# A change to a kernel

A Trainium2 kernel in raw Bass. Each change is traced through the code before it is run; then its result is given, and at the end why.

## The inputs

From the reference program:

~~~python
kernel_name = 'mk_seq_preln_d1_jaxref_r4_629980'
_drawn_inputs = setup_inputs
def setup_inputs(seed: int=0):
    np.random.seed(seed)
    _w = jnp.asarray
    def _L0_attn_setup():
        import jax, jax.numpy as jnp
        import numpy as np
        HID = 512
        HEADS = 16
        HD = HID // HEADS
        EPS = 1e-06
        def _heads(x, b, s):
            return x.reshape(b, s, HEADS, HD).transpose(0, 2, 1, 3)
        key = jax.random.key(seed)
        ks = jax.random.split(key, 9)
        s = 1.0 / np.sqrt(HID)
        return {'hidden_states': jax.random.normal(ks[0], (4, 1024, HID), jnp.float32), 'q_w': jax.random.normal(ks[1], (HID, HID), jnp.float32) * s, 'q_b': jnp.zeros((HID,), jnp.float32), 'k_w': jax.random.normal(ks[2], (HID, HID), jnp.float32) * s, 'k_b': jnp.zeros((HID,), jnp.float32), 'v_w': jax.random.normal(ks[3], (HID, HID), jnp.float32) * s, 'v_b': jnp.zeros((HID,), jnp.float32), 'o_w': jax.random.normal(ks[4], (HID, HID), jnp.float32) * s, 'o_b': jnp.zeros((HID,), jnp.float32)}
    _L0_attn_in = _L0_attn_setup()
    def _L0_ffn_setup():
        import math
        import jax, jax.numpy as jnp
        import numpy as np
        NUM_EXPERTS = 8
        TOP_K = 2
        CAP_FACTOR = 1.25
        D_MODEL = 512
        D_HIDDEN = 2048
        B, S = (4, 512)
        key = jax.random.key(seed)
        ks = jax.random.split(key, 6)
        x = jax.random.normal(ks[0], (B, S, D_MODEL), dtype=jnp.float32)
        gating_w = jax.random.normal(ks[1], (D_MODEL, NUM_EXPERTS), dtype=jnp.float32) * (1.0 / math.sqrt(D_MODEL))
        w1 = jax.random.normal(ks[2], (NUM_EXPERTS, D_MODEL, D_HIDDEN), dtype=jnp.float32) * (1.0 / math.sqrt(D_MODEL))
        b1 = jnp.zeros((NUM_EXPERTS, D_HIDDEN), dtype=jnp.float32)
        w2 = jax.random.normal(ks[3], (NUM_EXPERTS, D_HIDDEN, D_MODEL), dtype=jnp.float32) * (1.0 / math.sqrt(D_HIDDEN))
        b2 = jnp.zeros((NUM_EXPERTS, D_MODEL), dtype=jnp.float32)
        return {'x': x, 'gating_w': gating_w, 'w1': w1, 'b1': b1, 'w2': w2, 'b2': b2}
    _L0_ffn_in = _L0_ffn_setup()
    _d = {'L0_attn_hidden_states': _L0_attn_in['hidden_states'], 'L0_attn_q_w': _L0_attn_in['q_w'], 'L0_attn_q_b': _L0_attn_in['q_b'], 'L0_attn_k_w': _L0_attn_in['k_w'], 'L0_attn_k_b': _L0_attn_in['k_b'], 'L0_attn_v_w': _L0_attn_in['v_w'], 'L0_attn_v_b': _L0_attn_in['v_b'], 'L0_attn_o_w': _L0_attn_in['o_w'], 'L0_attn_o_b': _L0_attn_in['o_b'], 'L0_ffn_gating_w': _L0_ffn_in['gating_w'], 'L0_ffn_w1': _L0_ffn_in['w1'], 'L0_ffn_b1': _L0_ffn_in['b1'], 'L0_ffn_w2': _L0_ffn_in['w2'], 'L0_ffn_b2': _L0_ffn_in['b2']}
    _x0 = _d['L0_attn_hidden_states']
    _d['L0_attn_hidden_states'] = jax.random.normal(jax.random.fold_in(jax.random.key(seed), 1), (4, 1024, 512), dtype=_x0.dtype)
    del _x0
    return _d
def setup_inputs(seed=0):
    import zlib
    import numpy as np
    out = dict(_drawn_inputs(seed))
    spreads = {'L0_attn_q_b': (0.0, 0.685),
     'L0_attn_k_b': (0.0, 0.8),
     'L0_attn_v_b': (0.0, 0.1),
     'L0_attn_o_b': (0.0, 0.1),
     'L0_ffn_b1': (0.0, 0.1),
     'L0_ffn_b2': (0.0, 0.1)}
    factors = {'L0_attn_q_w': 3.376}
    for name, (base, spread) in spreads.items():
        noise = np.random.default_rng([zlib.crc32(name.encode()), seed]).standard_normal(out[name].shape)
        drawn = base * np.exp(spread * noise) if base else spread * noise
        out[name] = jnp.asarray(drawn.astype(out[name].dtype))
    for name, factor in factors.items():
        out[name] = (out[name] * factor).astype(out[name].dtype)
    return out
~~~

## The kernel

This version passes the check below. Parts that the changes do not touch are left out, as marked.

~~~python
from contextlib import ExitStack
import concourse.bass as bass
from concourse import mybir
F32 = mybir.dt.float32
F32R = mybir.dt.float32r
I32 = mybir.dt.int32
ALU = mybir.AluOpType
ACT = mybir.ActivationFunctionType
AX = mybir.AxisListType
P = 128
HEAD_DIM = 32
LN_EPS = 1e-5
# ... lines 13 to 16 left out
PAD = 1024
PAD_SLOTS = 512
def moe_block(nc, x_in, wq_t, bq, wk_t, bk, wv_t, bv, wo_t, bo, gate_w, w1, b1, w2, b2, out):
    B, S, D = x_in.shape
    E, _, HID = w1.shape
    T = B * S
    NT = S // P
    NTILES = B * NT
    KC = D // P
    G = KC
    HPG = P // HEAD_DIM
    CAP = T * TOP_K * CAPACITY_NUM // (E * CAPACITY_DEN)
    STRIDE = CAP + P
    SLOTS = E * STRIDE
    BT = 4
    TT = BT * P
    MC = HID // P
    PAIRS = MC // 2
    HB = S // 512
    R = NT * E
    TPE = 3
    XRING = 4
    RRING = 3
    QUADS = 4
# ... lines 41 to 44 left out
    normed = nc.dram_tensor("normed", [T + PAD, D], F32).ap()
    normed_t = normed[0:T, :].rearrange("(b t p) d -> b t p d", b=B, p=P)
    normed_quads = normed.rearrange("t (b r) -> (t b) r", b=QUADS)
    QUAD = P // QUADS
    x_quads = nc.dram_tensor("x_quads", [NTILES, QUADS * P * P], F32).ap()
    a_quads = nc.dram_tensor("a_quads", [NTILES, QUADS * P * P], F32).ap()
    table = nc.dram_tensor("slot_table", [SLOTS + PAD_SLOTS, 2], F32).ap()
    ctx = ExitStack()
    with ctx:
        def sb(name, shape, dt=F32, scope=ctx):
            return scope.enter_context(nc.sbuf_tensor(name, shape, dt))
        def sem(name):
            return ctx.enter_context(nc.semaphore(name))
# ... lines 58 to 62 left out
        ident = sb("ident", [P, P])
        plan_f = sb("plan_f", [P, 10, E + 1])
        half_i = sb("half_i", [P, E], I32)
        early = sb("early", [P, 1])
        plan = sb("plan", [P, E], I32)
        FOURS, EXTRA, BEFORE, PACKED, COUNT, THREES, WHOLE, FIRST, ALL, SHORT = range(10)
        rows_f = sb("rows_f", [P, 4, E, TPE])
        jgrid = sb("jgrid", [P, E, TPE])
        rows = sb("rows", [P, E + 1, TPE, 2], I32)
        grid_i = sb("grid_i", [P, 2, E, TPE], I32)
        b1_all = sb("b1_all", [P, E, MC])
        b1_cur = sb("b1_cur", [P, MC])
        b2_cur = sb("b2_cur", [P, D])
# ... lines 76 to 85 stand in the diff
        DE = D + E
        whi["k"], wlo["k"] = sa("wk_hi", [P, KC, D], F32R), sa("wk_lo", [P, KC, D], F32R)
        whi["v"], wlo["v"] = sa("wv_hi", [P, KC, DE], F32R), sa("wv_lo", [P, KC, DE], F32R)
        xt_hi = sa("xt_hi", [P, KC, S], F32R)
        xt_lo = sa("xt_lo", [P, KC, S], F32R)
        whi["q"], wlo["q"] = sa("wq_hi", [P, KC, D], F32R), sa("wq_lo", [P, KC, D], F32R)
        xn = sa("xn", [P, 2, D])
# ... lines 93 to 105 left out
        with ExitStack() as before_attention:
            stage = sb("stage", [P, 2, 2048], F32, before_attention)
# ... lines 108 to 142 left out
        tabinit_i = sa("tabinit_i", [P, SLOTS // P], I32)
        tabinit = sa("tabinit", [P, SLOTS // P, 2])
        padinit_i = sa("padinit_i", [P, PAD_SLOTS // P], I32)
        padinit = sa("padinit", [P, PAD_SLOTS // P, 2])
        tok_id = sa("tok_id", [P, T // P], I32)
        ei = sa("ei", [P, E], I32)
# ... lines 149 to 157 left out
        base = sa("base", [P, E, NT + 1])
        m = sa("m", [P, 11, NT])
        slot_i = sa("slot_i", [P, 2, 2, NT], I32)
        rec = sa("rec", [P, 2, 2, NT, 2])
        RM, RS, G1, G2, I1, I2, VA, VB, SA, SB, WS = range(11)
        n_ = sem
# ... lines 164 to 204 left out
        ids_done = n_("ids_done")
# ... lines 206 to 263 left out
        def quad_tokens(row):
            return row.rearrange("p (q i) -> p q i", i=QUAD)
        def turned_rows(k):
            return xq[:].rearrange("p h (a k i) -> p k (h a) i", a=QUADS, k=KC)[:, k]
        def chunk(row, k):
            return row.rearrange("p (i k) -> p k i", k=KC)[:, k]
# ... lines 270 to 273 left out
        def carry(eng):
            eng.sem_inc(carrier, 1)
        def tiles_of(eng, e):
            n = eng.value_load(plan[0:1, slice(e, e + 1) if isinstance(e, int) else bass.ds(e, 1)],
                               min_val=0, max_val=1024 * (TPE * E + 1) + 1023)
            return (n >> 4) & 3, (n >> 2) & 3, n & 3, n >> 10
        def threes_of(eng, e):
            n = eng.value_load(plan[0:1, bass.ds(e, 1)], min_val=0, max_val=1024 * (TPE * E + 1) + 1023)
# ... lines 282 to 284 left out
        def alloc_b():
            names = {}
            def b(name, shape, dt=F32):
                names[name] = sb(name, shape, dt, pb)
            def raw(name, shape):
                with ExitStack() as over:
                    names[name] = sb(name, shape, F32, over)
# ... lines 292 to 296 left out
            b("xg", [P, BT, D])
# ... lines 298 to 300 left out
            raw("w2_raw", [P, MC, D])
            b("w2_lo", [P, MC, D], F32R)
            b("w2_hi", [P, MC, D], F32R)
            b("ys", [P, BT, D])
            b("xq", [P, BT, D])
# ... lines 306 to 309 left out
        w1_raw, w2_raw = nb["w1_raw"], nb["w2_raw"]
        xg, et_hi, et_lo, h32, h_hi, h_lo = (nb[k] for k in ("xg", "et_hi", "et_lo", "h32", "h_hi", "h_lo"))
        ys, xq = nb["ys"], nb["xq"]
        w1_landed = [n_(f"w1_landed{j}") for j in range(PAIRS)]
        w2_landed = [n_(f"w2_landed{j}") for j in range(PAIRS)]
        w1_split_hi, w1_ready = n_("w1_split_hi"), n_("w1_ready")
        w2_split_hi, w2_ready = n_("w2_split_hi"), n_("w2_ready")
# ... lines 317 to 324 stand in the diff
        et_full, et_split_hi, et_ready = n_("et_full"), n_("et_split_hi"), n_("et_ready")
        h_full, h32_done, h_split_hi, h_ready = n_("h_full"), n_("h32_done"), n_("h_split_hi"), n_("h_ready")
        mm2_done, y_full = n_("mm2_done"), n_("y_full")
        y_set, y_done = n_("y_set"), n_("y_done")
        ctx.enter_context(pb)
        h_bank = bank[1:3]
        et_bank = bank[3:5]
        y_bank = [bank[i] for i in (0, 5, 6, 7)]
        LAG = 2
        TRIMMED = 14
        TURN_AT = {12 + h: h for h in range(BT)}
# ... lines 336 to 338 left out
        Y_AT = {10 + h: h for h in range(BT)}
# ... lines 340 to 342 left out
        def _(sp):
# ... lines 344 to 353 left out
            def send_x(v):
                sp.wait_ge(xn_done, v + 1)
                sp.dma_start(x_quads[v].rearrange("(b p r) -> p b r", b=QUADS, p=P),
                             xn[:, v % 2, :].rearrange("p (b r) -> p b r", b=QUADS)).then_inc(x_sent, 16)
# ... lines 358 to 360 left out
            def send_a(v):
                sp.wait_ge(at_done, v + 1)
                sp.dma_start(a_quads[v].rearrange("(b p r) -> p b r", b=QUADS, p=P),
                             at[:, v % 2, :].rearrange("p (b r) -> p b r", b=QUADS)).then_inc(a_sent, 16)
# ... lines 365 to 383 left out
            def store_pads():
                sp.wait_ge(dconst_done, 3)
                zeros = zrow[:].unsqueeze(1).to_broadcast([P, PAD // P, D])
                sp.dma_start(normed[T:T + PAD, :].rearrange("(r p) d -> p r d", p=P), zeros).then_inc(zrow_stored, 16)
                sp.dma_start(out[T:T + PAD, :].rearrange("(r p) d -> p r d", p=P), zeros).then_inc(zrow_stored, 16)
                sp.dma_start(table[0:SLOTS, :].rearrange("(p s) c -> p s c", p=P), tabinit[:]).then_inc(tab_stored, 16)
                sp.dma_start(table[SLOTS:SLOTS + PAD_SLOTS, :].rearrange("(p s) c -> p s c", p=P), padinit[:]) \
# ... lines 391 to 401 left out
            with nc.allow_non_contiguous_dma(reason="512 biases"):
# ... lines 403 to 406 left out
            def load_w1(e, j):
                w1v = w1[e] if isinstance(e, int) else w1[bass.ds(e, 1)].rearrange("a d h -> (a d) h")
                sp.dma_start(w1_raw[:, :, 256 * j:256 * (j + 1)],
                             w1v[:, 256 * j:256 * (j + 1)].rearrange("(p c) h -> p c h", c=KC)) \
                    .then_inc(w1_landed[j], 16)
            def load_w2(e, j):
                w2v = w2[e] if isinstance(e, int) else w2[bass.ds(e, 1)].rearrange("a h d -> (a h) d")
                sp.dma_start(w2_raw[:, 2 * j:2 * j + 2, :],
                             w2v[256 * j:256 * (j + 1), :].rearrange("(c p) d -> p c d", p=P)) \
                    .then_inc(w2_landed[j], 16)
            def load_b2(e):
                b2v = b2[e:e + 1, :] if isinstance(e, int) else b2[bass.ds(e, 1), :]
                sp.dma_start(b2_cur[:], b2v.rearrange("a d -> (a d)").partition_broadcast(P)).then_inc(b2_landed, 16)
            for t in range(1, STEPS):
# ... lines 421 to 424 left out
                if t == 4:
                    load_matrix(3, wo_t)
                    with nc.allow_non_contiguous_dma(reason="biases laid out by partition"):
# ... lines 428 to 445 left out
                if t in EARLY_LOADS:
                    load_w1(0, EARLY_LOADS[t])
                if t == EARLY_W2:
                    sp.wait_ge(num_full, NTILES - NT)
                    load_w2(0, 0)
                    load_b2(0)
            sp.wait_ge(num_full, NTILES)
            load_w2(0, 1)
            store_normed(NTILES - 2)
            store_normed(NTILES - 1)
            load_w1(0, 4)
            load_w2(0, 2)
            load_w1(0, 5)
            load_w2(0, 3)
            load_w1(0, 6)
            load_w2(0, 4)
            load_w1(0, 7)
# ... lines 463 to 483 stand in the diff
            nc.gpsimd.memset(headmask[:], 1.0).then_inc(const_set, 1)
            nc.gpsimd.memset(upper[:], 1.0).then_inc(const_set, 1)
            nc.gpsimd.memset(nhalf[:], -0.5).then_inc(const_set, 1)
            nc.gpsimd.iota(tabinit_i[:], [[1, SLOTS // P]], base=0, channel_multiplier=SLOTS // P).then_inc(ids_done, 1)
            nc.gpsimd.iota(tok_id[:], [[P, T // P]], base=0, channel_multiplier=1).then_inc(ids_done, 1)
            nc.gpsimd.iota(ei[:], [[1, E]], base=0, channel_multiplier=0).then_inc(ids_done, 1)
# ... lines 490 to 496 stand in the diff
            nc.gpsimd.affine_select(out=ident[:], in_=ident[:], compare_op=ALU.not_equal, fill=1.0, base=0,
                                    pattern=[[-1, P]], channel_multiplier=1).then_inc(const_done, 1)
            nc.gpsimd.affine_select(out=headmask[:], in_=headmask[:], compare_op=ALU.is_ge, fill=0.0, base=0,
                                    pattern=[[-HEAD_DIM, HPG], [0, HEAD_DIM]], channel_multiplier=1).then_inc(mask_cut, 1)
            nc.gpsimd.affine_select(out=upper[:], in_=upper[:], compare_op=ALU.is_ge, fill=0.0, base=-1,
                                    pattern=[[1, P]], channel_multiplier=-1).then_inc(const_done, 1)
            pool.wait_ge(mask_cut, 1)
            nc.gpsimd.affine_select(out=headmask[:], in_=headmask[:], compare_op=ALU.is_ge, fill=0.0,
                                    base=HEAD_DIM - 1, pattern=[[HEAD_DIM, HPG], [0, HEAD_DIM]],
                                    channel_multiplier=-1).then_inc(const_done, 1)
# ... lines 507 to 510 left out
                nc.gpsimd.tensor_tensor(out_, tmp_, nhalf[:], ALU.pow).then_inc(ready, 1)
                pool.wait_ge(ready, v + 1)
            def load_table(e, t):
                at_ = (slice(e, e + 1) if isinstance(e, int) else bass.ds(e, 1),
                       slice(t, t + 1) if isinstance(t, int) else bass.ds(t, 1))
                first = pool.value_load(rows[0:1, at_[0], at_[1], 0], min_val=0, max_val=SLOTS + PAD_SLOTS - 3 * P)
                last = pool.value_load(rows[0:1, at_[0], at_[1], 1], min_val=0, max_val=SLOTS + PAD_SLOTS - P)
                carry(pool)
# ... lines 519 to 535 stand in the diff
                for h in range(BT):
                    nc.gpsimd.indirect_dma_start(
                        out=xg[:, h, :], out_offset=None, in_=normed,
# ... lines 539 to 557 stand in the diff
                pool.wait_ge(tabs_copied, 1)
            def hold_table(g):
                pool.wait_ge(tabg_landed, 32 * (g + 1))
                carry(pool)
                nc.gpsimd.tensor_copy(tab_m[:], tab_g[:]).then_inc(tabm_copied, 1)
                pool.wait_ge(tabm_copied, g)
                carry(pool)
            def keep_table(g):
                for h in range(BT):
                    pool.wait_ge(added[h], 16 * g)
                carry(pool)
                nc.gpsimd.tensor_copy(tab_s[:], tab_m[:]).then_inc(tabs_copied, 1)
                pool.wait_ge(tabs_copied, g + 1)
                carry(pool)
            def add_previous(g):
                for i, h in enumerate(Y_ORDER):
                    pool.wait_ge(y_done, BT * g + i + 1)
                    carry(pool)
                    nc.gpsimd.indirect_dma_start(
                        out=out, out_offset=bass.IndirectOffsetOnAxis(ap=tab_s[:, h, 0:1].bitcast(I32), axis=0),
                        in_=ys[:, h, :], in_offset=None, compute_op=ALU.add, bounds_check=T - 1, oob_is_err=False,
                    ).then_inc(added[h], 16)
            def scatter(b, part):
                pool.wait_ge(rec_done, b + 1)
                c, first = part // 2, NT // 2 * (part % 2)
                for i in range(first, first + NT // 2):
                    nc.gpsimd.indirect_dma_start(
                        out=table, out_offset=bass.IndirectOffsetOnAxis(ap=slot_i[:, b % 2, c, i:i + 1], axis=0),
                        in_=rec[:, b % 2, c, i, :], in_offset=None, bounds_check=SLOTS - 1, oob_is_err=False,
# ... lines 587 to 591 left out
            def norm_scale_2(v, part):
                one = slice(v, v + 1)
                pool.wait_ge(mv2_done, v + 1)
                nc.gpsimd.tensor_scalar(ve2[:, one], mv2[:, v, 1:2], part, LN_EPS, ALU.mult, ALU.add).then_inc(ve2_done, 1)
# ... lines 596 to 598 left out
                nc.gpsimd.tensor_scalar(shift2[:, one], mv2[:, v, 0:1], rstd2[:, one], -1.0, ALU.mult, ALU.mult) \
                    .then_inc(shift2_done, 1)
            def mean_2(v):
                pool.wait_ge(x1_done, v + 1)
                nc.gpsimd.tensor_scalar(mv2[:, v, 0:1], sum2[:, v:v + 1], 1.0 / D, None, ALU.mult).then_inc(mean2_done, 1)
            for t in range(STEPS):
# ... lines 605 to 618 left out
                if v is not None:
                    one = slice(v, v + 1)
                    norm_scale(v, mv_done, mv[:, v, 1:2], ve[:, one], rstd[:, one], ve_done, rstd_done)
                    nc.gpsimd.tensor_tensor(std[:, one], ve[:, one], rstd[:, one], ALU.mult).then_inc(std_done, 1)
# ... lines 623 to 631 left out
                if t == EARLY_TABLE:
                    nc.gpsimd.dma_start(tab_g[:], table[0:TT, :].rearrange("(h p) c -> p h c", p=P)).then_inc(tabg_landed, 32)
                if t == EARLY_TABLE + 2:
# ... lines 635 to 637 left out
                    pool.wait_ge(tabg_landed, 32)
                if t in EARLY_GATHERS:
                    for h in EARLY_GATHERS[t]:
                        nc.gpsimd.indirect_dma_start(
                            out=xg[:, h, :], out_offset=None, in_=normed[0:EARLY_BATCHES * S, :],
                            in_offset=bass.IndirectOffsetOnAxis(ap=tab_g[:, h, 0:1].bitcast(I32), axis=0),
# ... lines 644 to 654 left out
                pool.wait_ge(x1_stored[i], 16 * (NTILES // 2))
            pool.wait_ge(zrow_stored, 32)
            pool.wait_ge(plan_ready, 1)
            load_table(0, 0)
            gather_second()
            hold_table(1)
            pool.wait_ge(gathered_rows, 32 * BT)
            pool.wait_ge(et_full, 2 * KC + 1)
            def tile(g, e, t):
                load_table(e, t)
                add_previous(g)
                gather_next(g)
                keep_table(g)
                hold_table(g + 1)
            def expert(e):
                _, _, extra, before = tiles_of(pool, e)
                with pool.Fori(0, TPE - 1) as t:
                    with pool.If(t < extra):
                        tile(before + t, e, t + 1)
                tile(before + extra, e + 1, 0)
            with pool.Fori(0, E) as e:
                expert(e)
# ... lines 677 to 683 stand in the diff
            def matrix_hi(m, half):
                act.wait_ge(st_landed[2 * (m % 2) + half], 16 * (m // 2 + 1))
                nc.scalar.activation(whi[MATRICES[m]][:, 2 * half:2 * half + 2, 0:D], matrix_half(m, half), ACT.Copy) \
                    .then_inc(st_hi, 1)
            act.sem_inc(h32_done, 2)
            def split_hi(src, dst, done):
                nc.scalar.activation(dst, src[:].rearrange("p (c t) -> p c t", c=KC), ACT.Copy).then_inc(done, 1)
# ... lines 691 to 698 left out
            def rows_hi(g, k):
# ... lines 700 to 703 left out
                else:
                    act.wait_ge(et_turned, BT * g)
# ... lines 706 to 711 left out
            def b1_load(e, before):
                src = b1_all[:, e, :] if isinstance(e, int) else b1_all[:, bass.ds(e, 1), :].rearrange("p a c -> p (a c)")
                act.wait_ge(h32_done, MC * before + 2)
                carry(act)
                nc.scalar.activation(b1_cur[:], src, ACT.Copy).then_inc(b1_copied, 1)
                act.wait_ge(b1_copied, e + 1)
                carry(act)
            def relu(g, mm):
                act.wait_ge(h_full, MC * g + mm + 1)
                act.wait_ge(h_ready, MC * g + mm + 1)
                nc.scalar.activation(h32[:, mm % 2, :], h_bank[mm % 2][:], ACT.Relu, bias=b1_cur[:, mm:mm + 1]) \
                    .then_inc(h32_done, 1)
            def tile(e, g, final, last):
                split = final and not last
                for mm in range(4, MC):
# ... lines 727 to 733 left out
                tile_end(e, g, split, last)
            def tile_end(e, g, split, last):
                if last:
                    return
                act.wait_ge(h_full, MC * (g + 1))
# ... lines 739 to 778 left out
            for t in range(STEPS):
# ... lines 780 to 830 left out
                if t == EARLY_TABLE + 1:
                    act.wait_ge(q_full, N_ATT)
                    act.wait_ge(kvd_done, 2 * B)
                    nc.scalar.activation(xg[:], zrow[:].unsqueeze(1).to_broadcast([P, BT, D]), ACT.Copy).then_inc(xg_cleared, 1)
# ... lines 835 to 884 left out
            for mm in range(2, MC):
# ... lines 886 to 891 left out
            def expert(e, last):
                _, _, extra, before = tiles_of(act, e)
                with act.Fori(0, TPE - 1) as t:
                    with act.If(t < extra):
                        tile(e, before + t, False, False)
                tile(e, before + extra, True, last)
            with act.Fori(0, E - 1) as e:
# ... lines 899 to 901 left out
        def _(dve):
            ve_ = nc.vector
            dve.sem_inc(h_ready, 2)
            dve.sem_inc(et_ready, 1)
            dve.sem_inc(et_turned, BT)
            dve.sem_inc(y_done, BT)
            ve_.memset(ones[:], 1.0).then_inc(ones_set, 1)
            ve_.memset(zrow[:], 0.0).then_inc(dconst_done, 1)
            ve_.memset(padinit[:], 0.0)
            ve_.memset(tabinit[:], 0.0).then_inc(base_zeroed, 1)
            ve_.memset(pair_v[:, 512:V0 + DE], 0.0).then_inc(half_zeroed, 1)
            ve_.memset(pair_o[:, O0:512], 0.0).then_inc(half_zeroed, 1)
            ve_.memset(vx[:, :, :, P:P + 1], 1.0)
            ve_.memset(base[:, :, NT], 0.0).then_inc(base_zeroed, 1)
# ... lines 916 to 934 stand in the diff
                dve.wait_ge(st_hi, 2 * m + half + 1)
                ve_.tensor_tensor(wlo[MATRICES[m]][:, two, 0:D], matrix_half(m, half),
                                  whi[MATRICES[m]][:, two, 0:D].bitcast(F32), ALU.subtract).then_inc(st_lo, 1)
            def split_lo(src, dst, hi, done):
                ve_.tensor_tensor(dst, src[:].rearrange("p (c t) -> p c t", c=KC), hi.bitcast(F32),
                                  ALU.subtract).then_inc(done, 1)
            def w1_lo_part(e, j):
                dve.wait_ge(w1_split_hi, PAIRS * e + j + 1)
                cols = slice(256 * j, 256 * (j + 1))
                ve_.tensor_tensor(w1_lo[:, :, cols], w1_raw[:, :, cols], w1_hi[:, :, cols].bitcast(F32),
                                  ALU.subtract).then_inc(w1_ready, 1)
            def w2_lo_part(e, j):
                dve.wait_ge(w2_split_hi, PAIRS * e + j + 1)
                two = slice(2 * j, 2 * j + 2)
# ... lines 949 to 955 stand in the diff
                dve.wait_ge(et_split_hi, KC * g + k + 1)
                if isinstance(g, int):
                    src = h_bank[k % 2] if g == 0 else et_bank[k % 2]
                    ve_.tensor_tensor(et_lo[:, k, :], src[:], et_hi[:, k, :].bitcast(F32), ALU.subtract) \
                        .then_inc(et_ready, 1)
                else:
                    ve_.tensor_tensor(quad_tokens(et_lo[:, k, :]), turned_rows(k),
                                      quad_tokens(et_hi[:, k, :]).bitcast(F32), ALU.subtract).then_inc(et_ready, 1)
            def y_weighted(g):
                dve.wait_ge(y_set, BT * (g + 1))
                for i, h in enumerate(Y_ORDER):
                    if i < 2:
                        dve.wait_ge(y_full, 2 * g + i + 1)
                    else:
                        dve.wait_ge(mm2_done, MC * (g + 1) + 4)
                    ve_.scalar_tensor_tensor(out=ys[:, h, :], in0=y_bank[h][:], scalar=tab_s[:, h, 1:2], in1=ys[:, h, :],
                                             op0=ALU.mult, op1=ALU.add).then_inc(y_done, 1)
            def hidden(g, mm):
                v = MC * g + mm
                dve.wait_ge(h32_done, v + 3)
                dve.wait_ge(mm2_done, v + 1)
# ... lines 977 to 980 left out
            def tile(e, g, final, last):
                split = final and not last
                for mm in range(4, MC):
# ... lines 984 to 988 left out
                    if mm in TURN_AT and not last:
                        next_turned(g, TURN_AT[mm])
                tile_end(e, g, split, last)
            def tile_end(e, g, split, last):
                if last:
# ... lines 994 to 1013 left out
            def quads_turned(dst, src):
                return ve_.transpose(dst.rearrange("p (k i a) -> p k a i", k=KC, a=QUADS),
                                     src.rearrange("p (a j k) -> p k a j", a=QUADS, k=KC))
            def normalize_x(v):
# ... lines 1018 to 1020 left out
                ve_.tensor_scalar(xn[:, v % 2, :], xb[:, v % XRING, :], mv[:, v, 0:1], rstd[:, v:v + 1],
                                  ALU.subtract, ALU.mult).then_inc(xn_done, 1)
# ... lines 1023 to 1029 left out
            def state(b):
# ... lines 1031 to 1035 left out
                for g in range(G):
                    ve_.scalar_tensor_tensor(out=kvb[:, g, :], in0=bvb[:, P * g:P * (g + 1)], scalar=ks[:, b % 2, g:g + 1],
                                             in1=acc[g // 2][:, g % 2, 0:P], op0=ALU.mult, op1=ALU.add) \
# ... lines 1039 to 1043 left out
                ve_.tensor_tensor(kvd[:, b % 2, :, 0:P], kvb[:], hm.unsqueeze(1).to_broadcast([P, G, P]), ALU.mult) \
                    .then_inc(kvd_done, 1)
                ve_.tensor_tensor(kvd[:, b % 2, :, P:P + HPG], ks[:, b % 2, :].unsqueeze(2).to_broadcast([P, G, HPG]),
                                  headmask[:, :, 0].unsqueeze(1).to_broadcast([P, G, HPG]), ALU.mult) \
                    .then_inc(kvd_done, 1)
            def residual(v):
# ... lines 1050 to 1056 left out
                else:
                    ve_.scalar_tensor_tensor(out=x1[:, v % 2, :], in0=pair_o[:, O0:O0 + D], scalar=1.0,
                                             in1=xr[:, v % RRING, :], op0=ALU.mult, op1=ALU.add,
                                             accum_out=sum2[:, v:v + 1]).then_inc(x1_done, 1)
                dve.wait_ge(std_done, v + 1)
                ve_.scalar_tensor_tensor(out=lgs[:, v, :], in0=lgx[:, v, :], scalar=std[:, v:v + 1],
                                         in1=pair_o[:, O0 + D:O0 + DE], op0=ALU.mult, op1=ALU.add).then_inc(lgs_done, 1)
# ... lines 1064 to 1090 left out
            def attention(v):
                dve.wait_ge(num_full, v + 1)
                sides = ((bank[6][:, 0:(G - 1) * W], slice(0, G - 1)), (z_cols(v), slice(G - 1, G)))
# ... lines 1094 to 1103 left out
                for src, gs in sides:
                    ng = gs.stop - gs.start
                    ins = ve_.tensor_tensor(
                        at[:, v % 2, P * gs.start:P * gs.stop].rearrange("p (g h c) -> p g h c", h=HPG, c=HEAD_DIM),
                        src.rearrange("p (g c) -> p g c", c=W)[:, :, 0:P].rearrange("p g (h c) -> p g h c", h=HPG),
                        zi[:, 1, gs, :].unsqueeze(3).to_broadcast([P, ng, HPG, HEAD_DIM]), ALU.mult)
# ... lines 1110 to 1129 left out
            def route_logits(b):
                step, k = stepper(b, 0)
                tiles = slice(NT * b, NT * (b + 1))
# ... lines 1133 to 1136 left out
                step(ve_.tensor_tensor(lg[:], over(0), wide(dm[:]), ALU.mult))
                step(ve_.tensor_tensor(lg[:], lg[:], over(1), ALU.add))
                step(ve_.tensor_tensor(lg[:], lg[:], lgs[:, tiles, :], ALU.add))
                step(ve_.tensor_tensor(lg[:], lg[:], wide(rstd2[:, tiles]), ALU.mult))
# ... lines 1141 to 1143 left out
            def choose(step, c):
                step(ve_.tensor_reduce(col(G1 + c), gt[:], AX.X, ALU.max))
                step(ve_.tensor_tensor(tmp[:, 0], gt[:], wide(col(G1 + c)), ALU.not_equal))
                step(ve_.scalar_tensor_tensor(out=tmp[:, 0], in0=tmp[:, 0], scalar=float(E), in1=efw, op0=ALU.mult,
                                              op1=ALU.add))
            def route_gates(b):
# ... lines 1150 to 1153 left out
                step(ve_.tensor_tensor(gt[:], gt[:], wide(col(WS)), ALU.mult))
                choose(step, 0)
                assert k[1] == PARTS[1]
            def route_choices(b):
# ... lines 1158 to 1160 left out
                step(ve_.scalar_tensor_tensor(out=gt[:], in0=oh[:, 0], scalar=-2.0, in1=gt[:], op0=ALU.mult,
# ... lines 1162 to 1167 left out
            def route_positions(b):
                step, k = stepper(b, 3)
                step(ve_.tensor_copy(totals[:, :, 0], base[:, :, NT]))
# ... lines 1171 to 1173 left out
                step(ve_.tensor_tensor_scan(base[:].rearrange("p e t -> p (e t)"), keep[:].rearrange("p e t -> p (e t)"),
                                            totals[:].rearrange("p e t -> p (e t)"), 0.0, ALU.mult, ALU.add))
                ve_.tensor_tensor(pos[:].rearrange("p t e -> p e t"),
                                  cum_bank(b)[:, 0:R].rearrange("p (t e) -> p e t", e=E), base[:, :, 0:NT],
# ... lines 1178 to 1183 left out
                if b == EARLY_BATCHES - 1:
                    ve_.tensor_scalar(early[:], base[:, 0, NT:NT + 1], float(TT), None, ALU.min).then_inc(early_done, 1)
                    dve.wait_ge(early_done, 1)
            def route_records(b):
# ... lines 1188 to 1191 left out
                step(ve_.tensor_tensor(tmp[:], pos[:].unsqueeze(1).to_broadcast([P, 2, NT, E]), oh[:], ALU.mult))
                step(ve_.tensor_reduce(both(SA), tmp[:], AX.X, ALU.add))
                step(ve_.tensor_scalar(both(VA), both(SA), float(CAP), float(SLOTS), ALU.is_ge, ALU.mult))
                step(ve_.tensor_tensor(both(SA), both(SA), both(VA), ALU.add))
                step(ve_.scalar_tensor_tensor(out=slot_i[:, b % 2], in0=both(I1), scalar=float(STRIDE), in1=both(SA),
                                              op0=ALU.mult, op1=ALU.add))
                step(ve_.tensor_tensor(rec[:, b % 2, :, :, 1], both(G1),
                                       col(WS).unsqueeze(1).to_broadcast([P, 2, NT]), ALU.mult))
                ids = tok_id[:, b * NT:(b + 1) * NT].unsqueeze(1).to_broadcast([P, 2, NT])
                ve_.tensor_copy(rec[:, b % 2, :, :, 0].bitcast(I32), ids).then_inc(rec_done, 1)
                assert k[1] == PARTS[4], k[1]
            def x_lo(src, v):
                cols = slice(P * (v % NT), P * (v % NT + 1))
# ... lines 1205 to 1209 left out
            for t in range(STEPS):
# ... lines 1211 to 1221 left out
                if t == GATES:
                    dve.wait_ge(small_landed, 80)
                    ve_.tensor_tensor(gw[:, :, E:2 * E], gw[:, :, 0:E], bot[:].unsqueeze(2).to_broadcast([P, KC, E]),
                                      ALU.mult).then_inc(gwb_done, 1)
# ... lines 1226 to 1231 left out
                if t == QUERY - 1:
                    dve.wait_ge(small_landed, 80)
                    ve_.tensor_scalar(bq_neg[:], bqt[:], -1.0, None, ALU.mult).then_inc(bq_ready, 1)
# ... lines 1235 to 1329 left out
            fours, extra, threes = plan_f[:, FOURS, 0:E], plan_f[:, EXTRA, 0:E], plan_f[:, THREES, 0:E]
            planning(ve_.memset(plan_f[:], 0.0))
            planning(ve_.memset(plan_f[:, BEFORE, 0:1], 1.0))
            planning(ve_.tensor_scalar(rows_of, base[:, :, NT], float(CAP), None, ALU.min))
# ... lines 1334 to 1336 left out
            for blocks, test in ((3, ALU.is_gt), (4, ALU.is_le), (6, ALU.is_gt), (7, ALU.is_gt), (8, ALU.is_le),
                                 (8, ALU.is_le), (9, ALU.is_gt)):
                planning(ve_.scalar_tensor_tensor(out=fours, in0=rows_of, scalar=float(blocks * P), in1=fours,
                                                  op0=test, op1=ALU.add))
            for blocks in (4, 8):
                planning(ve_.scalar_tensor_tensor(out=extra, in0=rows_of, scalar=float(blocks * P), in1=extra,
# ... lines 1343 to 1346 left out
            planning(ve_.scalar_tensor_tensor(out=threes, in0=extra, scalar=1.0, in1=fours, op0=ALU.add,
                                              op1=ALU.subtract))
            whole, first, all_, short = (plan_f[:, c, 0:E] for c in (WHOLE, FIRST, ALL, SHORT))
            planning(ve_.tensor_scalar(half_i[:], rows_of, float(P - 1), None, ALU.add))
            planning(ve_.tensor_scalar(half_i[:], half_i[:], 6, 1, ALU.logical_shift_right, ALU.bitwise_and))
# ... lines 1352 to 1354 left out
            planning(ve_.tensor_tensor(first, threes, whole, ALU.subtract))
            planning(ve_.scalar_tensor_tensor(out=short, in0=whole, scalar=float(-TPE), in1=first, op0=ALU.add,
                                              op1=ALU.mult))
            planning(ve_.tensor_scalar(short, short, float(TPE), None, ALU.add))
            planning(ve_.tensor_scalar(first, fours, float(TT), None, ALU.mult))
            planning(ve_.scalar_tensor_tensor(out=all_, in0=threes, scalar=float(3 * P), in1=first, op0=ALU.mult,
                                              op1=ALU.add))
            packed = plan_f[:, PACKED, 0:E]
            planning(ve_.tensor_scalar(packed, plan_f[:, BEFORE, 0:E], 1024.0, 4.0, ALU.mult, ALU.add))
            planning(ve_.scalar_tensor_tensor(out=packed, in0=whole, scalar=64.0, in1=packed, op0=ALU.mult, op1=ALU.add))
            planning(ve_.scalar_tensor_tensor(out=packed, in0=short, scalar=256.0, in1=packed, op0=ALU.mult, op1=ALU.add))
            planning(ve_.scalar_tensor_tensor(out=packed, in0=extra, scalar=5.0, in1=packed, op0=ALU.mult, op1=ALU.add))
            planning(ve_.scalar_tensor_tensor(out=packed, in0=fours, scalar=12.0, in1=packed, op0=ALU.mult, op1=ALU.add))
            wide_threes = threes.unsqueeze(2).to_broadcast([P, E, TPE])
            planning(ve_.tensor_tensor(rows_f[:, 1], jgrid[:], wide_threes, ALU.subtract))
            planning(ve_.tensor_scalar(rows_f[:, 1], rows_f[:, 1], 0.0, None, ALU.max))
            planning(ve_.scalar_tensor_tensor(out=rows_f[:, 0], in0=rows_f[:, 1], scalar=float(P), in1=rows_f[:, 0],
                                              op0=ALU.mult, op1=ALU.add))
            planning(ve_.tensor_tensor(rows_f[:, 2], jgrid[:], wide_threes, ALU.is_ge))
            planning(ve_.tensor_tensor(rows_f[:, 0], rows_f[:, 0], first.unsqueeze(2).to_broadcast([P, E, TPE]), ALU.add))
            planning(ve_.tensor_tensor(rows_f[:, 1], rows_f[:, 2], all_.unsqueeze(2).to_broadcast([P, E, TPE]), ALU.mult))
            planning(ve_.tensor_tensor(rows_f[:, 0], rows_f[:, 0], rows_f[:, 1], ALU.subtract))
            planning(ve_.scalar_tensor_tensor(out=rows_f[:, 3], in0=rows_f[:, 0], scalar=float(-SLOTS), in1=rows_f[:, 2],
                                              op0=ALU.add, op1=ALU.mult))
            planning(ve_.tensor_scalar(rows_f[:, 3], rows_f[:, 3], float(SLOTS + 3 * P), None, ALU.add))
# ... lines 1380 to 1383 left out
            for mm in range(6, MC):
# ... lines 1385 to 1387 left out
            def expert(e, last):
                _, _, extra_, before = tiles_of(dve, e)
                with dve.Fori(0, TPE - 1) as t:
                    with dve.If(t < extra_):
                        tile(e, before + t, False, False)
                tile(e, before + extra_, True, last)
            with dve.Fori(0, E - 1) as e:
# ... lines 1395 to 1397 left out
        def _(pe):
            mm_ = nc.tensor.matmul
            pe.sem_inc(mm2_done, 4)
            pe.sem_inc(et_full, 1)
            def warm(times, cols=P):
                for _ in range(times):
# ... lines 1404 to 1408 left out
            def product(out_, left, right, n, first=True, last=True, matrix=None, shared=False, begun=None):
                for c in range(n):
# ... lines 1411 to 1414 left out
                    ins = mm_(out_, lh, rh, start=(first and c == 0), stop=False, skip_group_check=shared)
# ... lines 1416 to 1418 left out
                    ins = mm_(out_, ll, rh, start=False, stop=(last and c == n - 1), skip_group_check=shared)
# ... lines 1420 to 1425 left out
            def second_turned(g, k0):
                if k0 == 0:
                    pe.wait_ge(gathered_rows, 32 * BT)
                pe.wait_ge(et_ready, KC * g + k0 + 1)
                for k in (k0, k0 + 1):
                    for h in range(BT):
                        ins = nc.tensor.transpose(et_bank[k % 2][:, P * h:P * (h + 1)], chunk(xg[:, h, :], k), ident[:])
                    ins.then_inc(et_full, 1)
            def rows_turned_early(k):
                if k == 0:
                    pe.wait_ge(gathered_rows, 16 * BT)
                    pe.wait_ge(qp_done, N_ATT)
                    pe.wait_ge(v_done, NTILES)
                if k >= 2:
                    pe.wait_ge(et_ready, k)
                for h in range(BT):
                    ins = nc.tensor.transpose(h_bank[k % 2][:, P * h:P * (h + 1)], chunk(xg[:, h, :], k), ident[:])
                ins.then_inc(et_full, 1)
            def first_layer(e, g, s, cols_, begun=None):
                if s % 2 == 0:
                    pe.wait_ge(w1_ready, PAIRS * e + s // 2 + 1)
                pe.wait_ge(h32_done, MC * g + s + 1)
                if s == 0:
                    pe.wait_ge(et_ready, KC * g + KC + 1)
                cols = slice(P * s, P * (s + 1))
                product(h_bank[s % 2][:, 0:cols_], lambda k: (w1_hi[:, k, cols], w1_lo[:, k, cols]),
                        lambda k: (et_hi[:, k, 0:cols_], et_lo[:, k, 0:cols_]), KC, begun=begun).then_inc(h_full, 1)
            def hidden_ready(e, g, n):
                if n % 2 == 0:
                    pe.wait_ge(w2_ready, PAIRS * e + n // 2 + 1)
                pe.wait_ge(h_ready, MC * g + n + 3)
                if n == 0 and not (isinstance(g, int) and g == 0):
                    pe.wait_ge(y_done, BT * (g + 1))
            def block_product(n, h):
                toks = slice(P * h, P * (h + 1))
                return product(y_bank[h][:], lambda k: (h_hi[:, n % 4, toks], h_lo[:, n % 4, toks]),
                               lambda k: (w2_hi[:, n, :], w2_lo[:, n, :]), 1, first=(n == 0), last=(n == MC - 1))
            def fourth_block(e, g, n):
                hidden_ready(e, g, n)
                ins = block_product(n, Y_ORDER[0])
                if n == MC - 1:
                    ins.then_inc(y_full, 1)
            def three_blocks(e, g, n):
# ... lines 1469 to 1471 left out
                ins.then_inc(mm2_done, 1)
            def last_pair(e, g):
                n = MC - 2
# ... lines 1475 to 1481 left out
                mid.then_inc(mm2_done, 1)
                ins.then_inc(mm2_done, 1)
            def second_layer(e, g, n):
                fourth_block(e, g, n)
                if n < MC - 2:
                    three_blocks(e, g, n)
                elif n == MC - 1:
                    last_pair(e, g)
            def tile(e, g, t, threes, whole, short):
                for s in range(MC + LAG):
                    with pe.If(t >= threes):
                        if s < MC:
                            first_layer(e, g, s, TT)
                        if s >= LAG:
                            fourth_block(e, g, s - LAG)
# ... lines 1497 to 1558 left out
            for t in range(STEPS):
# ... lines 1560 to 1636 left out
                if v is not None:
# ... lines 1638 to 1645 left out
                    for g in range(G):
                        first = KV0[g // 2] + (P + 1) * (g % 2)
# ... lines 1648 to 1680 left out
            with nc.Fori(0, E, engines=[pe.engine], head_slot={pe.engine: 0}) as e:
                _, threes, extra, before = tiles_of(pe, e)
# ... lines 1683 to 1708 left out
~~~

## The check

Each version is built for the chip and then run in the instruction-level simulator with its race detector on. The run must end, and the outputs must be finite and agree with the reference within bounds. A version can fail by a data race, a semaphore race, a deadlock, NaN or inf, wrong values, a read of memory that it has not written, or a refusal by the build. The simulator fills memory that was never written with NaN and refuses most reads of bytes that still belong to an earlier tile.

## Change 1, to the kernel above

~~~diff
--- before.py
+++ after.py
@@ -76,10 +76,6 @@
         tab_g = sb("tab_g", [P, BT, 2])
         tab_m = sb("tab_m", [P, BT, 2])
         tab_s = sb("tab_s", [P, BT, 2])
-        tab_q = sb("tab_q", [P, BT * QUADS])
-        quad_rows = sb("quad_rows", [P, BT * QUADS], I32)
-        quad_i = sb("quad_i", [P, 2], I32)
-        quad_f = sb("quad_f", [P, 1])
         pa = ExitStack()
         sa = lambda name, shape, dt=F32: sb(name, shape, dt, pa)
         whi, wlo = {}, {}
@@ -317,8 +313,9 @@
         b1_landed, b1_copied = n_("b1_landed"), n_("b1_copied")
         b2_landed = n_("b2_landed")
         tabg_landed, tabs_copied = n_("tabg_landed"), n_("tabs_copied")
-        tabq_landed, tabm_copied, quads_done = n_("tabq_landed"), n_("tabm_copied"), n_("quads_done")
+        tabm_copied = n_("tabm_copied")
         et_turned = n_("et_turned")
+        spread_done = n_("spread_done")
         gathered_rows = n_("gathered_rows")
         gathered = [n_(f"gathered{i}") for i in range(BT)]
         added = [n_(f"added{i}") for i in range(BT)]
@@ -463,21 +460,43 @@
             for j in range(5, PAIRS):
                 load_w2(0, j)
             sp.wait_ge(plan_ready, 1)
+            def spread(g):
+                for h in range(BT):
+                    sp.wait_ge(gathered[h], 16 * g)
+                carry(sp)
+                sp.wait_ge(et_turned, BT * g)
+                carry(sp)
+                for a in range(QUADS):
+                    for b in range(QUADS):
+                        sp.dma_start(xg[QUAD * b:QUAD * (b + 1), :, P * a:P * (a + 1)],
+                                     xq[QUAD * a:QUAD * (a + 1), :, P * b:P * (b + 1)]).then_inc(spread_done, 16)
+            def next_weights(e, g, s):
+                if s < MC:
+                    sp.wait_ge(h_full, MC * g + s + 1)
+                    carry(sp)
+                    load_w1(e + 1, s // 2)
+                if s > LAG:
+                    sp.wait_ge(mm2_done, MC * g + s - LAG + 1 + 4)
+                    carry(sp)
+                    load_w2(e + 1, s // 2 - 1)
             with sp.Fori(0, E - 1) as e:
                 _, _, extra, before = tiles_of(sp, e)
+                with sp.Fori(0, TPE - 1) as t:
+                    with sp.If(t < extra):
+                        spread(before + t)
                 g = before + extra
-                for s in range(1, MC + LAG, 2):
-                    if s < MC:
-                        sp.wait_ge(h_full, MC * g + s + 1)
-                        carry(sp)
-                        load_w1(e + 1, s // 2)
-                    if s > LAG:
-                        sp.wait_ge(mm2_done, MC * g + s - LAG + 1 + 4)
-                        carry(sp)
-                        load_w2(e + 1, s // 2 - 1)
+                next_weights(e, g, 1)
+                next_weights(e, g, 3)
+                spread(g)
+                for s in range(5, MC + LAG, 2):
+                    next_weights(e, g, s)
                 sp.wait_ge(y_set, BT * (g + 1))
                 carry(sp)
                 load_b2(e + 1)
+            _, _, extra, before = tiles_of(sp, E - 1)
+            with sp.Fori(0, TPE - 1) as t:
+                with sp.If(t < extra):
+                    spread(before + t)
         @block.gpsimd
         def _(pool):
             nc.gpsimd.memset(ident[:], 0.0).then_inc(const_set, 1)
@@ -490,7 +509,6 @@
             nc.gpsimd.iota(padinit_i[:], [[1, PAD_SLOTS // P]], base=0, channel_multiplier=PAD_SLOTS // P).then_inc(ids_done, 1)
             nc.gpsimd.iota(grid_i[:, 0], [[0, E], [1, TPE]], base=0, channel_multiplier=0).then_inc(ids_done, 1)
             nc.gpsimd.iota(grid_i[:, 1], [[STRIDE, E], [3 * P, TPE]], base=0, channel_multiplier=0).then_inc(ids_done, 1)
-            nc.gpsimd.iota(quad_i[:, 0:1], [[0, 1]], base=0, channel_multiplier=1).then_inc(ids_done, 1)
             nc.gpsimd.memset(rows[:, E, :, 0:1], SLOTS).then_inc(const_set, 1)
             nc.gpsimd.memset(rows[:, E, :, 1:2], SLOTS + 3 * P).then_inc(const_set, 1)
             pool.wait_ge(const_set, 6)
@@ -519,17 +537,6 @@
                 nc.gpsimd.dma_start(tab_g[:, 0:3, :], table[bass.ds(first, 3 * P), :].rearrange("(h p) c -> p h c", p=P)) \
                     .then_inc(tabg_landed, 16)
                 nc.gpsimd.dma_start(tab_g[:, 3, :], table[bass.ds(last, P), :]).then_inc(tabg_landed, 16)
-                with nc.allow_non_contiguous_dma(reason="row numbers, by quadrant"):
-                    for b in range(QUADS):
-                        quad = slice(QUAD * b, QUAD * (b + 1))
-                        nc.gpsimd.dma_start(
-                            tab_q[quad, 0:3 * QUADS],
-                            table[bass.ds(first, 3 * P), 0:1].rearrange("(q i) c -> i (q c)", i=QUAD)) \
-                            .then_inc(tabq_landed, 16)
-                        nc.gpsimd.dma_start(
-                            tab_q[quad, 3 * QUADS:4 * QUADS],
-                            table[bass.ds(last, P), 0:1].rearrange("(q i) c -> i (q c)", i=QUAD)) \
-                            .then_inc(tabq_landed, 16)
             def gather_second():
                 pool.wait_ge(tabg_landed, 64)
                 pool.wait_ge(et_full, KC + 1)
@@ -539,19 +546,14 @@
                         in_offset=bass.IndirectOffsetOnAxis(ap=tab_g[:, h, 0:1].bitcast(I32), axis=0),
                     ).then_inc(gathered_rows, 16)
             def gather_next(g):
-                pool.wait_ge(tabq_landed, 128 * (g + 1))
-                pool.wait_ge(et_turned, BT * g)
-                carry(pool)
-                nc.gpsimd.tensor_scalar(quad_rows[:], tab_q[:].bitcast(I32), float(QUADS), quad_f[:], ALU.mult, ALU.add) \
-                    .then_inc(quads_done, 1)
-                pool.wait_ge(quads_done, g)
+                pool.wait_ge(tabg_landed, 32 * (g + 2))
+                pool.wait_ge(et_ready, KC * g + KC + 1)
                 carry(pool)
                 for h in range(BT):
-                    for a in range(QUADS):
-                        nc.gpsimd.indirect_dma_start(
-                            out=xg[:, h, P * a:P * (a + 1)], out_offset=None, in_=normed_quads,
-                            in_offset=bass.IndirectOffsetOnAxis(ap=quad_rows[:, QUADS * h + a:QUADS * h + a + 1], axis=0),
-                        ).then_inc(gathered[h], 16)
+                    nc.gpsimd.indirect_dma_start(
+                        out=xq[:, h, :], out_offset=None, in_=normed,
+                        in_offset=bass.IndirectOffsetOnAxis(ap=tab_g[:, h, 0:1].bitcast(I32), axis=0),
+                    ).then_inc(gathered[h], 16)
             def keep_first():
                 pool.wait_ge(gathered_rows, 16 * BT)
                 nc.gpsimd.tensor_copy(tab_s[:], tab_g[:]).then_inc(tabs_copied, 1)
@@ -677,7 +679,7 @@
             _, _, extra, before = tiles_of(pool, E - 1)
             add_previous(before + extra + 1)
             for h in range(BT):
-                pool.wait_ge(gathered[h], 64 * (before + extra))
+                pool.wait_ge(gathered[h], 16 * (before + extra))
                 pool.wait_ge(added[h], 16 * (before + extra + 1))
         @block.scalar
         def _(act):
@@ -916,19 +918,15 @@
             ve_.memset(keep[:, :, 1:NT + 1], 1.0).then_inc(base_zeroed, 1)
             ve_.memset(keep[:, :, 0], 0.0).then_inc(base_zeroed, 1)
             dve.wait_ge(base_zeroed, 4)
-            dve.wait_ge(ids_done, 7)
+            dve.wait_ge(ids_done, 6)
             ve_.tensor_scalar(tabinit[:, :, 0].bitcast(I32), tabinit_i[:], PAD_SLOTS - 1, T, ALU.bitwise_and,
                               ALU.bitwise_or).then_inc(dconst_done, 1)
             ve_.tensor_scalar(padinit[:, :, 0].bitcast(I32), padinit_i[:], PAD_SLOTS - 1, T + PAD_SLOTS,
                               ALU.bitwise_and, ALU.bitwise_or).then_inc(dconst_done, 1)
             ve_.tensor_copy(jgrid[:], grid_i[:, 0])
             ve_.tensor_copy(rows_f[:, 0], grid_i[:, 1])
-            ve_.tensor_scalar(quad_i[:, 1:2], quad_i[:, 0:1], 5, 3, ALU.logical_shift_right, ALU.bitwise_and) \
-                .then_inc(ids_done, 1)
-            dve.wait_ge(ids_done, 8)
-            ve_.tensor_copy(quad_f[:], quad_i[:, 1:2])
             ve_.tensor_copy(ef[:], ei[:]).then_inc(ids_done, 1)
-            dve.wait_ge(ids_done, 9)
+            dve.wait_ge(ids_done, 7)
             dve.wait_ge(const_done, 3)
             def matrix_lo(m, half):
                 two = slice(2 * half, 2 * half + 2)
@@ -949,7 +947,7 @@
                 ve_.tensor_tensor(w2_lo[:, two, :], w2_raw[:, two, :], w2_hi[:, two, :].bitcast(F32),
                                   ALU.subtract).then_inc(w2_ready, 1)
             def next_turned(g, h):
-                dve.wait_ge(gathered[h], 64 * g)
+                dve.wait_ge(spread_done, 16 * QUADS * QUADS * g)
                 ve_.transpose(xq[:, h, :].rearrange("p (a k i) -> p a k i", a=QUADS, k=KC),
                               xg[:, h, :].rearrange("p (a i k) -> p a k i", a=QUADS, k=KC)).then_inc(et_turned, 1)
             def rows_lo(g, k):
~~~

### Trace

1. Hunks, in order.
 - SBUF names `tab_q`, `quad_rows`, `quad_i`, `quad_f` go.
 - Semaphores `tabq_landed` and `quads_done` go; `spread_done` comes.
 - The sync queue gains `spread(g)`: 16 copies xq→xg, [32, 4, 128] each. Weight loads move into `next_weights`, and a tail of spreads is added for expert E-1.
 - Pool loses one `iota` into `quad_i`.
 - `load_table` loses its eight `tab_q` DMAs.
 - `gather_next` gathers whole rows of `normed` into `xq`, indexed directly by `tab_g`.
 - The final pool wait goes from 64 to 16 per tile.
 - `ids_done` thresholds become 6 and 7.
 - `next_turned` waits on `spread_done` at 256·g.

2. `ids_done`. The printed iotas that increment it are `tabinit_i`, `tok_id`, `ei`, `padinit_i`, `grid_i[:, 0]` and `grid_i[:, 1]`, which makes 6. The `ef` copy makes 7. `dve.wait_ge(ids_done, 6)` and `dve.wait_ge(ids_done, 7)` agree. Only the removed tensor_scalar and tensor_copy used `quad_i`. Closed.

3. Layout. In the old form, `quad_rows[32b+i, 4h+a]` is 4·token(h, 32a+i) + b. So xg[32b+i, h, 128a+r] held normed[token(h, 32a+i), 128b+r]. In the new form xq[32a+i, h, 128b+r] holds that element, and the copy writes `xg[QUAD * b:..., :, P * a:...]` from `xq[QUAD * a:..., :, P * b:...]`. The index matches for every a and b. Each copy steps partitions in dim 0 only and has 512-byte runs; the Trainium skill's rule that the partition comes from dim 0 is kept. Pad tokens lie between T and T+1023, and `normed` has T + PAD rows. Closed.

4. Counts. `plan_f[:, BEFORE, 0:1]` is set to 1, so the first looped tile is g=1.
 - `tabg_landed`: the early table gives 32, `load_table(0, 0)` gives 64, and the load in tile 1 gives 96. `gather_next(1)` waits 32·3 = 96. Tile 2 gives 128, which is 32·4. The last tile G waits 32(G+2), which its own load reaches.
 - `gathered[h]`: 16 per tile. `spread(1)` waits 16 and the end waits 16·G. Agreed.
 - `spread_done`: 16 copies × 16 = 256 per tile. `next_turned(1, h)` waits 16·4·4 = 256, the full count, so no partial completion of one copy can meet it. Copies for g+1 wait `et_turned` BT·(g+1), which comes after `next_turned(g)` and hence after 256·g. Closed.

5. Is `xg` free when a spread writes it? `spread(g)` waits `et_turned` BT·g. The start value is 4, so g=1 passes at once. At g=1 the last earlier readers of `xg` are PE's `second_turned` transposes. Pool waits `et_full` at 2·KC+1 before its loop, the gather follows, and sync waits `gathered[h]`; the chain covers it. At g=2 the wait is 8, reached by the four transposes of `next_turned(1, ·)` that read `xg`. Closed.

6. Is `xq` free when the gather writes it? Tile g's rows are read from `xq` by `rows_hi` on act and `rows_lo` on the vector engine. `et_ready` starts at 1 and rises 4 per tile, so KC·g+KC+1 (9 at g=1, 13 at g=2) means tile g's `rows_lo` is done. Each `rows_lo` waits `et_split_hi`, so act's read is done too. The previous spread's read of `xq` precedes `spread_done`, then `next_turned`, then `et_turned`, then `et_ready`. The overwrite by `next_turned(g, h)` waits for all 16 copies of spread g. `xq` shares memory with the attention phase, and `et_ready` 9 is after that phase's vector work, while pool has waited for PE's `et_full`. Closed on the printed lines.

7. Deadlock on the sync queue? In expert e, `next_weights` 1 and 3 need `h_full` MC·g+4 and `mm2_done` MC·g+6, which is block n=1 of tile g. Neither needs `next_turned(g)`. `spread(g)` then needs the gather, which needs `add_previous(g)`: `y_done` 4g+4, the previous tile's outputs. It also needs `et_ready` of tile g, which PE requires anyway at s=0. Loads for s=5 to 17 follow in the old order, and the vector engine first waits on `spread_done` at mm=12 (`TURN_AT`). Pool never waits on `spread_done`. Extra tiles get their spreads before the final one, with the same `t < extra`. The last tile is not turned (`not last`) and gets no spread. No cycle is seen.

8. Who else uses `tab_g` now? The old `gather_next` indexed by `quad_rows`, a separate buffer. Its next rewrite came after `pool.wait_ge(et_turned, BT * g)`, which implied the earlier gather had finished, since `next_turned(g-1)` waited `gathered[h]`. The new gather has `ap=tab_g[:, h, 0:1].bitcast(I32)`. The next writer of `tab_g` is `load_table` in the next trip, with `nc.gpsimd.dma_start(tab_g[:, 0:3, :], ...)` and `tab_g[:, 3, :]`. Is that write after the gather's read of its indices?

9. Pool's sequence for tile 1, then tile 2:
 - `load_table` fills `tab_g` (count 96).
 - `add_previous(1)` issues four scatters on `tab_s`.
 - `gather_next(1)` issues four gathers reading `tab_g`, raising `gathered[h]` to 16 on completion.
 - `keep_table(1)` waits `added[h]` 16, which is the scatters.
 - `tabs_copied` is waited at 2.
 - `hold_table(2)` waits `tabg_landed` 96 and `tabm_copied`, both about copies and the table load.
 - In tile 2, `load_table` does two value loads, a carry, and then the DMAs into `tab_g`.
 No wait in that list is on `gathered[h]`, `spread_done` or `et_turned`. The first later wait implying the gather is `et_ready` 13 in `gather_next(2)`, or possibly `y_done` in `add_previous(2)`. Both come after the `tab_g` DMAs are issued.

10. Does queue order close it? Both are DMAs issued from GpSimd. The Trainium skill's DMA page says two DMAs through the same engine are not ordered, and that the completion semaphore is the ordering an author has. It also says the Q7 cores generate software descriptors, so the indices may be read while they are generated, before the later DMA is issued. The skill does not say when the index operand is released.

11. The passing code bears on this. After `gather_second` there is `pool.wait_ge(gathered_rows, 32 * BT)` before the first looped `load_table`. `keep_first` waits `gathered_rows` 16·BT before a copy that only reads `tab_g`, ahead of `load_table(0, 0)`. `keep_table` waits `added[h]` before rewriting `tab_s`, the scatters' index buffer. Each index buffer was held until completion of the DMA using it; the new gather alone lacks such a hold. This is a write-after-read on `tab_g` with nothing printed ordering it, on every tile from 2 on.

12. Remaining places. The `next_weights` pieces keep 1, 3, …, 17 and the same thresholds. `spread_done` has sync-queue DMAs as its only increments. SBUF shrinks. Nothing else opens.

13. Weighing. Layout, counts, buffer reuse of xg and xq, and progress all close. The one open access is the table load into `tab_g` over the indices of an uncompleted indirect gather, unordered by any semaphore. If index reads count until the DMA completes, the race detector reports a race at the second looped tile; if they count as done at issue, the version passes. The forecast is a data race on `tab_g`.

Verdict before the run: it fails with a data race (chance of passing: 33 in 100).

### Result

The version failed with a data race.

~~~text
RaceCondition: Single-core race (core 0)
WRITE(tab_g) without proper synchronization with prior op READ(tab_g) that updates gathered0 to 16, but this WRITE only waited on gathered0 >= 0. The current op is SDMA packets on SWDGE queue 0 (qPoolDynamic) engines 0,1,2,3,4,5,6,7,8,9,10,11,12,13,14,15 (#85 on engine 0).
Prior Instruction I-1718 :  PL DMACopy out=[dt.float32@xq_set:[[2048, 128], [1, 512]]] in=[dt.float32@normed_set:[[512, 5120], [1, 512]], dt.int32@tab_g_set:[[8, 128], [1, 1]], R[Pool_last_index_1716]] queue=qPoolDynamic mode=Copy oob_is_err=True cce_op=AluOpType.bypass single_packet=False ant_dge_precooked=False  update:S[gathered0]+=16
Current Instruction I-1786 :  PL DMACopy out=[dt.float32@tab_g_set:[[8, 128], [2, 3], [1, 2]], R64[Pool_bcreg0_lo:Pool_bcreg0_hi]] in=[dt.float32@slot_table_set:R[Pool_tmp_1784][[2, 128], [256, 3], [1, 2]], R64[Pool_bcreg0_lo:Pool_bcreg0_hi]] queue=qPoolDynamic mode=Copy oob_is_err=True cce_op=AluOpType.bypass single_packet=False ant_dge_precooked=False  update:S[tabg_landed]+=16
~~~

## Trying a fix

Steps 8 to 11 found it: I-1718 is the `gather_next` read of `tab_g` that raises `gathered0` to 16, and I-1786 is the following `load_table` write, which waited on `gathered0 >= 0`. `keep_table(g)` must wait for all four gathers at 16·g before its `carry(pool)`.

~~~diff
--- before.py
+++ after.py
@@ -568,4 +568,5 @@
                 for h in range(BT):
                     pool.wait_ge(added[h], 16 * g)
+                    pool.wait_ge(gathered[h], 16 * g)
                 carry(pool)
                 nc.gpsimd.tensor_copy(tab_s[:], tab_m[:]).then_inc(tabs_copied, 1)
~~~

Each `gathered[h]` rises 16 per tile, so 16·g counts exactly the gathers already issued by `gather_next(g)`. Every later `load_table` then follows their index reads. Those gathers need only `tab_g` and `et_ready`, both already waited for, so the new waits close no cycle, and no space is added. The remaining risk is a later fault in the spread's chain over `xq`, `xg` and the weight loads, which traces clean on the printed lines. Chance of passing: 84 in 100.

The patched version passed the check.

The run confirms the patch under the race detector and bears out that the chain over `xq` and `xg` hid no second fault; the patched version was not run on a chip. It cures the fault and keeps the whole change. It gives up the overlap of a tile's gathers with the `tab_s` and `tab_m` copies and the next table load. The copies do not need that order; `load_table` does. The four waits could as well stand in `tile`, after `hold_table(g + 1)`, where they would still precede the next `load_table`.

## Why change 1 failed

The deciding rule: to the checker an indirect gather's read of its index buffer counts until the gather's own semaphore is raised, so a later DMA that refills that buffer is to be issued behind the gather's completion, and issue through the same engine does not replace that; the Trainium skill's page "DMA: Bandwidth & Descriptors" likewise names the completion semaphore as the ordering a kernel author has; here nothing waited for `gathered[h]` before `load_table` refilled `tab_g`. Before the change the looped gathers read `quad_rows`, whose rewrite stood behind `et_turned` BT·g and so behind the previous tile's `gathered[h]`; `tab_g` could be refilled in the loop once `hold_table` had copied it to `tab_m`. Whether a chip would suffer is unclear and was not run.

The trace in hindsight. The forecast was right, by the real cause. Steps 8, 9 and 11 decided it, and they hold; the result settles step 10's doubt for the checker: the index read counts until `gathered[h]` is raised. Step 3's bound on the pads is right: `padinit` ORs T + PAD_SLOTS with up to 511, giving at most T+1023. Recounted, `tabg_landed` 96 at tile 1, `spread_done` 256 and `et_ready` 9 and 13 agree with the code. Step 6 is too wide where it has tile g's rows read from `xq` for every g: for a plain integer g, `rows_lo` reads `h_bank` or `et_bank`, which the PE transposes fill for tiles 0 and 1, so `xq` holds rows only from tile 2 on; its conclusion stands. Steps 6 and 7 lean on left-out lines of `rows_hi` and the vector tile; the patched version, which passed, bears out their conclusions.

To carry over. When a change makes an indirect DMA take its indices from a buffer that a later instruction refills, check that a wait implying the gather's completion stands before the refill; a wait on the refill's own semaphore does not do it.
